# A change to a kernel

A Trainium2 kernel in Tile for eight cores. Each change is traced through the code before it is run; then its result is given, and at the end why.

## The inputs

From the reference program:

~~~python
kernel_name = 'mk_prb_d1_jaxref_r8_17d8d5'
_drawn_inputs = setup_float32
def setup_float32(seed: int=0):
    np.random.seed(seed)
    _w = jnp.asarray
    def _L0_attn_setup():
        import jax, jax.numpy as jnp
        import numpy as np
        D_MODEL = 128
        NUM_HEADS = 16
        D_HEAD = 64
        N_CTX = 256
        BATCH = 4
        NEG_INF = -10000000000.0
        key = jax.random.key(0)
        k1, k2, k3, k4, k5 = jax.random.split(key, 5)
        s = 1.0 / np.sqrt(D_MODEL).astype(np.float32)
        x = jax.random.normal(k1, (BATCH, N_CTX, D_MODEL), dtype=jnp.float32)
        W_K = jax.random.normal(k2, (NUM_HEADS, D_HEAD, D_MODEL), dtype=jnp.float32) * s
        W_Q = jax.random.normal(k3, (NUM_HEADS, D_HEAD, D_MODEL), dtype=jnp.float32) * s
        W_V = jax.random.normal(k4, (NUM_HEADS, D_HEAD, D_MODEL), dtype=jnp.float32) * s
        W_O = jax.random.normal(k5, (D_MODEL, NUM_HEADS * D_HEAD), dtype=jnp.float32) * s
        return {'x': x, 'W_K': W_K, 'W_Q': W_Q, 'W_V': W_V, 'W_O': W_O}
    _L0_attn_in = _L0_attn_setup()
    def _L0_ffn_setup():
        import jax, jax.numpy as jnp
        import numpy as np
        NUM_EXPERTS_TOTAL = 9
        TOP_K = 2
        key = jax.random.key(0)
        k0, k1, k2, k3, k4 = jax.random.split(key, 5)
        B, S, H, I = (2, 256, 128, 352)
        E = NUM_EXPERTS_TOTAL
        x = jax.random.normal(k0, (B, S, H), dtype=jnp.float32)
        Wr = jax.random.normal(k1, (H, E), dtype=jnp.float32) * 0.02
        Wg = jax.random.normal(k2, (E, H, I), dtype=jnp.float32) * 0.02
        Wu = jax.random.normal(k3, (E, H, I), dtype=jnp.float32) * 0.02
        Wd = jax.random.normal(k4, (E, I, H), dtype=jnp.float32) * 0.02
        return {'x': x, 'Wr': Wr, 'Wg': Wg, 'Wu': Wu, 'Wd': Wd}
    _L0_ffn_in = _L0_ffn_setup()
    _d = {'L0_attn_x': _L0_attn_in['x'], 'L0_attn_W_K': _L0_attn_in['W_K'], 'L0_attn_W_Q': _L0_attn_in['W_Q'], 'L0_attn_W_V': _L0_attn_in['W_V'], 'L0_attn_W_O': _L0_attn_in['W_O'], 'L0_ffn_Wr': _L0_ffn_in['Wr'], 'L0_ffn_Wg': _L0_ffn_in['Wg'], 'L0_ffn_Wu': _L0_ffn_in['Wu'], 'L0_ffn_Wd': _L0_ffn_in['Wd']}
    _x0 = _d['L0_attn_x']
    _d['L0_attn_x'] = jax.random.normal(jax.random.fold_in(jax.random.key(0), 1), (2, 1024, 128), dtype=_x0.dtype)
    del _x0
    return _d
def setup_float32(seed=0):
    import zlib
    import numpy as np
    out = dict(_drawn_inputs(seed))
    spreads = {}
    factors = {'L0_ffn_Wr': 8.0, 'L0_ffn_Wg': 8.0, 'L0_ffn_Wu': 8.0, 'L0_ffn_Wd': 8.0}
    for name, (base, spread) in spreads.items():
        noise = np.random.default_rng([zlib.crc32(name.encode()), seed]).standard_normal(out[name].shape)
        drawn = base * np.exp(spread * noise) if base else spread * noise
        out[name] = jnp.asarray(drawn.astype(out[name].dtype))
    for name, factor in factors.items():
        out[name] = (out[name] * factor).astype(out[name].dtype)
    return out
def setup_inputs():
    return {k: jnp.asarray(v).astype(jnp.bfloat16) for k, v in setup_float32(0).items()}
~~~

## The kernel

This version passes the check below.

~~~python
from contextlib import ExitStack
from concourse import bass, mybir
from concourse.libnrt import (
    PhysicalAddress,
    get_dma_mask_from_physical,
    logical_to_physical_core_id,
)
F32 = mybir.dt.float32
BF = mybir.dt.bfloat16
I32 = mybir.dt.int32
U32 = mybir.dt.uint32
AF = mybir.ActivationFunctionType
ALU = mybir.AluOpType
AX = mybir.AxisListType
ET = mybir.EngineType
CORES = 8
GROUP = 4
NE = 9
INTER = 352
N_PRE = 4
LAG = 2
DEPTH = 3
SCORE_BOUND4 = 236.0
def input_shard_spec():
    heads = ("core_b", "hbm")
    return {
        "L0_attn_x": ("core_a", None, None),
        "L0_attn_W_K": (heads, None, None),
        "L0_attn_W_Q": (heads, None, None),
        "L0_attn_W_V": (heads, None, None),
        "L0_attn_W_O": (None, heads),
    }
def _engines(src, dst, want, taken):
    free = get_dma_mask_from_physical(src, dst) & ~taken
    mine = [e for e in range(16) if free >> e & 1][:want]
    assert len(mine) == want
    return sum(1 << e for e in mine)
def _chip(arm):
    rank = arm.logical % CORES
    base = arm.logical - rank
    phys = [
        logical_to_physical_core_id((base + k) % 128, arm.node_id_4, trn_type="TRN2")
        for k in range(CORES)
    ]
    assert phys[rank] == arm.pa.phys
    return rank, phys
def kernel(tc, ins, outs):
    with tc.manual_schedule(engines={ET.PE, ET.Activation, ET.DVE, ET.Pool}):
        _body(tc, ins, outs)
def _body(tc, ins, outs):
    nc = tc.nc
    x, wk, wq, wv, wo = (ins["L0_attn_" + k] for k in ("x", "W_K", "W_Q", "W_V", "W_O"))
    wr, wg, wu, wd = (ins["L0_ffn_" + k] for k in ("Wr", "Wg", "Wu", "Wd"))
    out = outs[0]
    units = [("p", e, None) for e in range(NE)] + [
        ("q", e, e + 1 if e + 1 < NE else None) for e in range(0, NE, 2)
    ]
    cw_d = nc.dram_tensor("cw_d", [NE, 256], BF)
    with (
        tc.sbuf_pool(name="cst", bufs=1) as cst,
        tc.sbuf_pool(name="wrk", bufs=3) as wrk,
        tc.sbuf_pool(name="ptp", bufs=5) as ptp,
        tc.collective(
            replica_groups=[list(range(CORES))],
            shared_outs=[
                (recv := cst.tile([128, GROUP, 256], BF, name="recv"))[:],
                (gath := cst.tile([128, CORES, 256], BF, name="gath"))[:],
            ],
            sems=2,
        ) as cc,
        tc.psum_pool(name="ps_z", bufs=2) as ps_z,
    ):
        phase = ExitStack()
        ps_s = phase.enter_context(tc.psum_pool(name="ps_s", bufs=2))
        ps_m = phase.enter_context(tc.psum_pool(name="ps_m", bufs=2))
        xs = cst.tile([128, 8, 128], BF, name="xs")
        xflat = x[0]
        wqs = cst.tile([128, 2, 128], BF, name="wqs")
        wks = cst.tile([128, 2, 128], BF, name="wks")
        wvs = cst.tile([128, 2, 128], BF, name="wvs")
        wos = cst.tile([128, 256], BF, name="wos")
        def load_x(eng, h):
            eng.dma_start(
                out=xs[:, 4 * h : 4 * h + 4, :],
                in_=xflat[512 * h : 512 * h + 512, :].rearrange("(p t) d -> p t d", p=128),
            )
        def load_w(eng, s, w):
            eng.dma_start(out=s[:], in_=w.rearrange("(i j) h d -> (j h) i d", j=2))
        load_x(nc.sync, 0)
        load_w(nc.scalar, wqs, wq)
        load_w(nc.sync, wks, wk)
        load_x(nc.scalar, 1)
        load_w(nc.sync, wvs, wv)
        nc.sync.dma_start(out=wos[:], in_=wo[:, :])
        pid = nc.sync.partition_id()
        xm = cst.tile([128, 2, 128], BF, name="xm")
        nc.sync.dma_start(
            out=xm[:],
            in_=xflat[bass.ds((pid % GROUP) * 256, 256), :].rearrange("(p t) d -> p t d", p=128),
        )
        wrs = cst.tile([128, NE], BF, name="wrs")
        nc.sync.dma_start(out=wrs[:], in_=wr[:, :])
        wgs = cst.tile([128, NE, INTER], BF, name="wgs")
        nc.sync.dma_start(out=wgs[:], in_=wg.rearrange("e d i -> d e i"))
        wus = cst.tile([128, NE, INTER], BF, name="wus")
        nc.sync.dma_start(out=wus[:], in_=wu.rearrange("e d i -> d e i"))
        wds = cst.tile([128, NE, 3, 128], BF, name="wds")
        nc.sync.dma_start(
            out=wds[:, :, 0:2, :], in_=wd[:, 0:256, :].rearrange("e (p c) h -> p e c h", c=2)
        )
        nc.sync.dma_start(
            out=wds[0:96, :, 2, :], in_=wd[:, 256:352, :].rearrange("e p h -> p e h")
        )
        nc.scalar.preload_act_table_set("natural_log_exp_and_others")
        wtile = cst.tile([128, 512], BF, name="wtile")
        nc.vector.memset(wtile[:], 0.0)
        cwp = cst.tile([128, 2, 128], BF, name="cwp")
        nc.vector.memset(cwp[:], 0.0)
        ident = cst.tile([128, 128], BF, name="ident")
        nc.gpsimd.memset(ident[:], 1.0)
        nc.gpsimd.affine_select(
            out=ident[:], in_=ident[:], pattern=[[1, 128]], compare_op=ALU.is_equal,
            fill=0.0, base=0, channel_multiplier=-1,
        )
        eps = cst.tile([128, 1], F32, name="eps")
        nc.gpsimd.memset(eps[:], 1e-5)
        ones_b = cst.tile([128, 128], BF, name="ones_b")
        nc.gpsimd.memset(ones_b[:], 1.0 / 128.0)
        ones_f = cst.tile([128, 1], F32, name="ones_f")
        nc.gpsimd.memset(ones_f[:], 1.0)
        vaug = cst.tile([128, 8, 4, 65], BF, name="vaug")
        nc.gpsimd.memset(vaug[:, :, :, 64:65], 1.0)
        iota9 = cst.tile([128, NE], F32, name="iota9")
        nc.gpsimd.iota(iota9[:], pattern=[[1, NE]], base=0, channel_multiplier=0,
                       allow_small_or_imprecise_dtypes=True)
        def warm(n, size=512):
            wp = ps_z.tile([128, 512], F32, name="z")
            for _ in range(n):
                nc.tensor.matmul(wp[:, 0:size], lhsT=wtile[:, 0:128], rhs=wtile[:, 0:size], start=True, stop=True)
        wqkT = cst.tile([128, 2, 2, 128], BF, name="wqkT")
        wvoT = cst.tile([128, 2, 2, 128], BF, name="wvoT")
        wvT, woT = wvoT[:, 0], wvoT[:, 1]
        xnT = cst.tile([128, 1024], BF, name="xnT")
        st = cst.tile([128, 10, 6], F32, name="st")
        mv = cst.tile([128, 10, 2], F32, name="mv")
        rstd = cst.tile([128, 10], F32, name="rstd")
        xn = cst.tile([128, 8, 128], BF, name="xn")
        QT = cst.tile([128, 2, 1024], BF, name="QT")
        KT = cst.tile([128, 2, 1024], BF, name="KT")
        def stats(src, k0, k1, base):
            for t in range(k0, k1):
                nc.vector.bn_stats(st[:, t, :], src[:, t - base, :])
        def aggr(k0, k1):
            for t in range(k0, k1):
                nc.vector.bn_aggr(mv[:, t, :], st[:, t, :])
        def inv_std(k0, k1):
            nc.scalar.activation(rstd[:, k0:k1], mv[:, k0:k1, 1], AF.Ln, bias=eps[:])
            nc.scalar.activation(rstd[:, k0:k1], rstd[:, k0:k1], AF.Exp, scale=-0.5)
        def normed(eng, dst, src, k):
            eng.tensor_scalar(
                out=dst, in0=src, scalar1=mv[:, k, 0:1], scalar2=rstd[:, k : k + 1],
                op0=ALU.subtract, op1=ALU.mult,
            )
        def project(h, i, qk, eng, head=0, again=0):
            cols = slice(512 * h, 512 * h + 512)
            pp = ps_m.tile([128, 512], F32, name="m")
            for _ in range(1 + again):
                nc.tensor.matmul(pp[:], lhsT=wqkT[:, qk, i, :], rhs=xnT[:, cols], start=True, stop=True)
            dst = (QT, KT)[qk]
            if head:
                copy(eng, dst[:, i, 512 * h : 512 * h + head], pp[:, 0:head])
            copy(eng, dst[:, i, 512 * h + head : 512 * h + 512], pp[:, head:512])
        def copy(eng, dst, src):
            if eng is nc.scalar:
                eng.copy(dst, src)
            else:
                eng.tensor_copy(dst, src)
        def values(kb, eng, again=0):
            pp = ps_m.tile([128, 2, 256], F32, name="m")
            for u in [0] * again + [0, 1]:
                nc.tensor.matmul(
                    pp[:, u, :], lhsT=xnT[:, 128 * (kb + u) : 128 * (kb + u) + 128],
                    rhs=wvT.rearrange("p a b -> p (a b)"), start=True, stop=True,
                )
            copy(eng, vaug[:, kb : kb + 2, :, 0:64], pp[:].rearrange("p u (h d) -> p u h d", d=64))
        warm(4)
        pw = ps_m.tile([128, 2, 2, 128], F32, name="m")
        for k, w in enumerate((wqs, wks)):
            for i in range(2):
                nc.tensor.matmul(pw[:, k, i, :], lhsT=w[:, i, :], rhs=ident[:], start=True, stop=True)
            if k == 0:
                warm(2, 128)
        mm = ps_s.tile([128, 2, 512], F32, name="s")
        for i in range(2):
            for j in range(2):
                r = slice(64 * j, 64 * j + 64)
                nc.tensor.matmul(mm[:, j, 128 * i : 128 * i + 128], lhsT=wqs[r, i, :], rhs=wks[r, i, :],
                                 start=True, stop=True)
        stats(xs, 0, 4, 0)
        aggr(0, 4)
        inv_std(0, 4)
        nc.scalar.copy(wqkT[:], pw[:])
        mb = cst.tile([128, 2, 256], BF, name="mb")
        nc.scalar.copy(mb[:], mm[:, :, 0:256])
        stats(xs, 4, 7, 0)
        warm(2)
        warm(1, 256)
        pv = ps_m.tile([128, 2, 2, 128], F32, name="m")
        for i in range(2):
            nc.tensor.matmul(pv[:, 0, i, :], lhsT=wvs[:, i, :], rhs=ident[:], start=True, stop=True)
        for i in range(2):
            nc.tensor.matmul(pv[:, 1, i, :], lhsT=wos[:, 128 * i : 128 * i + 128], rhs=ident[:],
                             start=True, stop=True)
        normed(nc.gpsimd, xn[:, 3, :], xs[:, 3, :], 3)
        for t in range(3):
            normed(nc.vector, xn[:, t, :], xs[:, t, :], t)
        stats(xs, 7, 8, 0)
        aggr(4, 8)
        pts = [ps_z.tile([128, 256], F32, name="z") for _ in range(2)]
        for t in range(4):
            for u in range(2):
                nc.tensor.matmul(pts[u][:].rearrange("d (p t) -> d t p", t=4)[:, t, :], lhsT=xn[:, t, :],
                                 rhs=ident[:, 64 * u : 64 * u + 64], start=True, stop=True)
        nc.scalar.copy(xnT[:, 0:256], pts[0][:])
        nc.vector.tensor_copy(xnT[:, 256:512], pts[1][:])
        inv_std(4, 8)
        nc.vector.tensor_copy(wvoT[:], pv[:])
        for t in range(4, 6):
            normed(nc.gpsimd, xn[:, t, :], xs[:, t, :], t)
        project(0, 0, 0, nc.scalar)
        project(0, 0, 1, nc.vector, 128)
        for t in range(6, 8):
            normed(nc.vector, xn[:, t, :], xs[:, t, :], t)
        gg = ps_z.tile([128, 512], F32, name="z")
        for k in range(4):
            m_h = mb[:, k % 2, 128 * (k // 2) : 128 * (k // 2) + 128]
            nc.tensor.matmul(gg[:, 128 * k : 128 * k + 128], lhsT=m_h, rhs=m_h, start=True, stop=True)
        gsb = cst.tile([128, 512], BF, name="gsb")
        nc.scalar.copy(gsb[:], gg[:])
        warm(1)
        zn = cst.tile([128, 8, 256], BF, name="zn")
        zT = cst.tile([128, GROUP, 2, 256], BF, name="zT")
        op = cst.tile([128, GROUP, 2, 128], BF, name="op")
        def m_bank(shape, dtype):
            return ps_m.tile(shape, dtype, name="m")
        def project_a(c, bank=m_bank):
            pt = bank([128, 2, 256], BF)
            for u in range(2):
                for i in range(2):
                    nc.tensor.transpose(pt[:, i, 128 * u : 128 * u + 128],
                                        zn[:, 2 * c + u, 128 * i : 128 * i + 128], ident[:])
            nc.vector.tensor_copy(zT[:, c, :, :], pt[:])
        def project_b(c, bank=m_bank):
            po = bank([128, 2, 128], F32)
            for t in range(2):
                for i in range(2):
                    nc.tensor.matmul(
                        po[:, t, :],
                        lhsT=zT[:, c, i, :].rearrange("h (p t) -> h t p", t=2)[:, t, :],
                        rhs=woT[:, i, :], start=i == 0, stop=i == 1,
                    )
            nc.vector.tensor_copy(op[:, c, :, :], po[:])
        def scores(qg, hp, kb):
            q0 = max(512 * qg, 128 * kb)
            n = 512 * qg + 512 - q0
            sp = ps_s.tile([128, 2, 512], F32, name="s")
            for j in range(2):
                r = slice(64 * j, 64 * j + 64)
                nc.tensor.matmul(sp[:, j, 0:n], lhsT=KT[r, hp, 128 * kb : 128 * kb + 128],
                                 rhs=QT[r, hp, q0 : q0 + n], start=True, stop=True)
            pt = ptp.tile([128, 2, 512], BF, name="pt")
            nc.scalar.activation(pt[:, :, 0:n], sp[:, :, 0:n], AF.Exp, scale=0.125)
            if 128 * kb >= 512 * qg:
                nc.gpsimd.affine_select(
                    out=pt[:, :, 0:128], in_=pt[:, :, 0:128], pattern=[[0, 2], [1, 128]],
                    compare_op=ALU.is_ge, fill=0.0, base=0, channel_multiplier=-1,
                )
            return pt, q0
        zps = {}
        def weigh(qg, hp, kb, pt, q0):
            if kb == 0:
                zps[qg, hp] = [ps_z.tile([128, 2, 2, 65], F32, name="z") for _ in range(2)]
            zp = zps[qg, hp]
            for qt in range(q0 // 128, 4 * qg + 4):
                w = qt - 4 * qg
                for j in range(2):
                    nc.tensor.matmul(
                        zp[w // 2][:, w % 2, j, :],
                        lhsT=pt[:, j, 128 * qt - q0 : 128 * qt - q0 + 128],
                        rhs=vaug[:, kb, 2 * hp + j, :],
                        start=kb == 0 and w % 2 == 0 and j == 0,
                        stop=kb == qt and w % 2 == 1 and j == 1,
                        skip_group_check=True,
                    )
            if kb >= 4 * qg and kb % 2:
                v = kb % 4 // 2
                rs = wrk.tile([128, 2, 2, 1], F32, name="rs")
                nc.vector.reciprocal(rs[:], zp[v][:, :, :, 64:65])
                qt = 4 * qg + 2 * v
                nc.vector.tensor_tensor(
                    out=zn[:, qt : qt + 2, 128 * hp : 128 * hp + 128].rearrange("p a (j d) -> p a j d", d=64),
                    in0=zp[v][:, :, :, 0:64],
                    in1=rs[:].to_broadcast([128, 2, 2, 64]),
                    op=ALU.mult,
                )
        okf = cst.tile([1, 4], F32, name="okf")
        oki = cst.tile([1, 1], I32, name="oki")
        g4 = cst.tile([128, 4], F32, name="g4")
        gsq = cst.tile([128, 512], BF, name="gsq")
        def bound0():
            nc.gpsimd.tensor_tensor(out=gsq[:], in0=gsb[:], in1=gsb[:], op=ALU.mult)
        def bound1():
            nc.vector.tensor_reduce(out=g4[:], in_=gsq[:].rearrange("p (k c) -> p k c", k=4), axis=AX.X, op=ALU.add)
        def bound():
            g1 = ps_m.tile([128, 512], F32, name="m")
            nc.tensor.matmul(g1[0:1, 0:4], lhsT=ones_f[:], rhs=g4[:], start=True, stop=True)
            nc.vector.tensor_scalar(out=okf[:], in0=g1[0:1, 0:4], scalar1=SCORE_BOUND4, scalar2=None, op0=ALU.is_le)
            nc.vector.tensor_reduce(out=oki[:], in_=okf[:], axis=AX.X, op=ALU.min)
        def second_half():
            pt = ps_m.tile([128, 512], F32, name="m")
            for t in range(4):
                nc.tensor.matmul(pt[:].rearrange("d (p t) -> d t p", t=4)[:, t, :], lhsT=xn[:, 4 + t, :], rhs=ident[:],
                             start=True, stop=True)
            nc.vector.tensor_copy(xnT[:, 512:1024], pt[:])
        xmT = cst.tile([128, 2, 128], BF, name="xmT")
        wrh = cst.tile([128, 2, NE], BF, name="wrh")
        wrc = cst.tile([128, NE], F32, name="wrc")
        lg = cst.tile([128, 2, NE], F32, name="lg")
        mx = cst.tile([128, 2, 8], F32, name="mx")
        ix = cst.tile([128, 2, 8], U32, name="ix")
        ixf = cst.tile([128, 2, 2], F32, name="ixf")
        dl = cst.tile([128, 2, 1], F32, name="dl")
        w2 = cst.tile([128, 2, 2], F32, name="w2")
        ex = cst.tile([128, 2, 1], F32, name="ex")
        den = cst.tile([128, 2, 1], F32, name="den")
        cw = cst.tile([128, 2, NE], F32, name="cw")
        c2 = cst.tile([128, 2, NE], F32, name="c2")
        xnm = cst.tile([128, 2, 128], BF, name="xnm")
        xmn = cst.tile([128, 256], BF, name="xmn")
        cwT = cst.tile([128, 256], BF, name="cwT")
        cwb = cst.tile([128, NE, 256], BF, name="cwb")
        xe = cst.tile([128, NE, 256], BF, name="xe")
        def stats_m():
            stats(xm, 8, 10, 8)
            aggr(8, 10)
        def center():
            mu = ps_m.tile([128, NE], F32, name="m")
            nc.tensor.matmul(mu[:], lhsT=ones_b[:], rhs=wrs[:], start=True, stop=True)
            nc.vector.tensor_tensor(out=wrc[:], in0=wrs[:], in1=mu[:], op=ALU.subtract)
        def route0():
            pt = ps_m.tile([128, 2, 128], BF, name="m")
            for t in range(2):
                nc.tensor.transpose(pt[:, t, :], xm[:, t, :], ident[:])
            nc.vector.tensor_copy(wrh[:, 0, :], wrc[:])
            nc.vector.tensor_copy(xmT[:], pt[:])
            nc.vector.tensor_tensor(out=wrh[:, 1, :], in0=wrc[:], in1=wrh[:, 0, :], op=ALU.subtract)
        def route1b():
            for t in range(2):
                normed(nc.gpsimd, xnm[:, t, :], xm[:, t, :], 8 + t)
        def route1():
            lp = ps_m.tile([128, 2, NE], F32, name="m")
            for t in range(2):
                for k in range(2):
                    nc.tensor.matmul(lp[:, t, :], lhsT=xmT[:, t, :], rhs=wrh[:, k, :], start=k == 0, stop=k == 1)
            nc.vector.tensor_copy(lg[:], lp[:])
        def route2():
            for t in range(2):
                nc.vector.max(mx[:, t, :], lg[:, t, :])
            for t in range(2):
                nc.vector.max_index(ix[:, t, :], mx[:, t, :], lg[:, t, :])
            nc.vector.tensor_sub(dl[:], mx[:, :, 1:2], mx[:, :, 0:1])
            nc.vector.tensor_copy(ixf[:], ix[:, :, 0:2])
            nc.vector.tensor_mul(dl[:], dl[:], rstd[:, 8:10].rearrange("p (t o) -> p t o", o=1))
            nc.scalar.activation(ex[:], dl[:], AF.Exp)
        def route2b():
            nc.vector.tensor_scalar(out=den[:], in0=ex[:], scalar1=1.0, scalar2=None, op0=ALU.add)
            nc.vector.reciprocal(w2[:, :, 0:1], den[:])
            nc.vector.tensor_mul(w2[:, :, 1:2], ex[:], w2[:, :, 0:1])
            for t in range(2):
                for k, dst in ((0, cw), (1, c2)):
                    nc.gpsimd.tensor_scalar(out=dst[:, t, :], in0=iota9[:], scalar1=ixf[:, t, k : k + 1],
                                            scalar2=w2[:, t, k : k + 1], op0=ALU.is_equal, op1=ALU.mult)
            nc.gpsimd.tensor_add(cwp[:, :, 0:NE], cw[:], c2[:])
        def route3():
            pt = ps_m.tile([128, 2, 128], BF, name="m")
            for t in range(2):
                nc.tensor.transpose(pt[:, t, :], xnm[:, t, :], ident[:])
            nc.vector.tensor_copy(xmn[:], pt[:].rearrange("p a b -> p (a b)"))
        def route4():
            pt = ps_m.tile([128, 2, 128], BF, name="m")
            for t in range(2):
                nc.tensor.transpose(pt[:, t, :], cwp[:, t, :], ident[:])
            nc.vector.tensor_copy(cwT[0:NE, :], pt[0:NE].rearrange("p a b -> p (a b)"))
            nc.sync.dma_start(out=cw_d[:, :], in_=cwT[0:NE, :])
            nc.sync.dma_start(
                out=cwb[:], in_=cw_d[:, :].rearrange("(o e) t -> o e t", o=1).to_broadcast([128, NE, 256])
            )
        def gated(e0, e1):
            nc.gpsimd.tensor_tensor(
                out=xe[:, e0:e1, :], in0=cwb[:, e0:e1, :],
                in1=xmn[:].rearrange("p (o t) -> p o t", o=1).to_broadcast([128, e1 - e0, 256]), op=ALU.mult,
            )
        def cols(w, e, c):
            if c == 2:
                return w[:, e, 256:352]
            return w[:, e, 0:256].rearrange("d (p c) -> d c p", c=2)[:, c, :]
        def members(unit):
            kind, a, b = unit
            if kind == "p":
                return 128, [(a, 0), (a, 1)]
            return 96, [(a, 2)] + ([(b, 2)] if b is not None else [])
        def first(dst, unit, w, rhs):
            rows, mem = members(unit)
            for k, (e, c) in enumerate(mem):
                nc.tensor.matmul(dst[0:rows, 256 * k : 256 * k + 256], lhsT=cols(w, e, c), rhs=rhs(e),
                                 start=True, stop=True)
            return rows, 256 * len(mem)
        up = {}
        def upward(n_u):
            rows, mem = members(units[n_u])
            pu = ps_m.tile([128, 512], F32, name="m")
            _, n = first(pu, units[n_u], wus, lambda e: xmn[:])
            us = cst.tile([128, 512], BF, name="us%d" % n_u)
            e0, e1 = mem[0][0], mem[-1][0]
            if e0 == e1 and len(mem) == 2:
                g = cwb[0:rows, e0 : e0 + 1, :].to_broadcast([rows, 2, 256])
            else:
                g = cwb[0:rows, e0 : e1 + 1, :]
            nc.vector.tensor_tensor(
                out=us[0:rows, 0:n].rearrange("p (k t) -> p k t", t=256),
                in0=pu[0:rows, 0:n].rearrange("p (k t) -> p k t", t=256), in1=g, op=ALU.mult,
            )
            up[n_u] = us
        S, V = nc.scalar, nc.vector
        fill = {
            0: [lambda: values(0, V, 2), second_half],
            1: [lambda: values(2, S, 1), lambda: project(1, 0, 0, V, 0, 1)],
            2: [stats_m, center],
            3: [lambda: inv_std(8, 10), route0],
            4: [route1, bound0, route1b],
            5: [route2, lambda: project(1, 0, 1, V)],
            6: [route2b, lambda: values(4, V)],
            7: [lambda: values(6, V)],
            8: [lambda: project(0, 1, 0, V), route3],
            9: [lambda: project(0, 1, 1, V)],
            11: [route4],
            12: [lambda: project(1, 1, 0, V)],
            13: [bound1],
            14: [lambda: gated(2, 3)],
            15: [bound, lambda: project(1, 1, 1, V), lambda: gated(3, 4)],
            16: [lambda: project_a(0), lambda: gated(4, 6)],
            17: [lambda: project_b(0), lambda: upward(9), lambda: gated(6, 8)],
            18: [lambda: project_a(1), lambda: upward(10), lambda: gated(8, 9)],
            19: [lambda: project_b(1), lambda: upward(11)],
            20: [lambda: upward(12), lambda: gated(1, 2)],
            21: [lambda: upward(13), lambda: gated(0, 1)],
        }
        steps = [(qg, hp, kb) for hp in range(2) for qg in range(2) for kb in range(4 * qg + 4)]
        live = []
        for k, s in enumerate(steps):
            live.append(s + scores(*s))
            late = len(live) > LAG and 0 < live[0][2] < 4 * live[0][0]
            if late:
                weigh(*live.pop(0))
            for f in fill.get(k - 1, []):
                f()
            if len(live) > LAG:
                weigh(*live.pop(0))
        hid = {}
        order = [9, 10, 11, 12, 2, 3, 13, 4, 5, 6, 7, 8, 0, 1]
        def hidden(n_u, bank):
            unit = units[n_u]
            pg = bank()
            u_ap = up[n_u] if n_u in up else bank()
            rows, n = first(pg, unit, wgs, lambda e: xmn[:])
            if n_u not in up:
                first(u_ap, unit, wus, lambda e: xe[:, e, :])
            gs = wrk.tile([128, 512], BF, name="gs")
            nc.scalar.activation(gs[0:rows, 0:n], pg[0:rows, 0:n], AF.Silu)
            hid[n_u] = rows, n, gs, u_ap
        def mult(n_u):
            rows, n, gs, u_ap = hid[n_u]
            hs = cst.tile([128, 512], BF, name="hs%d" % n_u)
            nc.vector.tensor_tensor(out=hs[0:rows, 0:n], in0=gs[0:rows, 0:n], in1=u_ap[0:rows, 0:n], op=ALU.mult)
            hid[n_u] = hs
        def bank(shape=(128, 512), dtype=F32):
            return ps_g.tile(list(shape), dtype, name="g")
        weigh(*live.pop(0))
        phase.close()
        phase = ExitStack()
        ps_g = phase.enter_context(tc.psum_pool(name="ps_g", bufs=6))
        hidden(order[0], bank)
        weigh(*live.pop(0))
        project_a(2, bank)
        hidden(order[1], bank)
        project_b(2, bank)
        project_a(3, bank)
        mult(order[0])
        hidden(order[2], bank)
        project_b(3, bank)
        hidden(order[3], bank)
        warm(2)
        for k in range(1, N_PRE):
            mult(order[k])
        ok = nc.values_load(oki[0:1, 0:1], min_val=0, max_val=1)
        with tc.If(ok < 1):
            causal = cst.tile([128, 1920], F32, name="causal")
            nc.gpsimd.memset(causal[:], 3.0e38)
            nc.gpsimd.affine_select(
                out=causal[:], in_=causal[:], pattern=[[-1, 1920]], compare_op=ALU.is_ge,
                fill=-3.0e38, base=896, channel_multiplier=1,
            )
            with tc.For_i(0, 8, 1) as qt:
                qc = cst.tile([128, 2, 128], BF, name="qc")
                nc.vector.tensor_copy(qc[:], QT[:, :, bass.ds(qt * 128, 128)])
                for hh in range(4):
                    r = slice(64 * (hh % 2), 64 * (hh % 2) + 64)
                    sc = cst.tile([128, 1024], F32, name="sc")
                    for k0 in range(0, 1024, 512):
                        sp = bank()
                        nc.tensor.matmul(sp[:], lhsT=qc[r, hh // 2, :],
                                         rhs=KT[r, hh // 2, k0 : k0 + 512], start=True, stop=True)
                        nc.vector.tensor_tensor(out=sc[:, k0 : k0 + 512], in0=sp[:],
                                                in1=causal[:, bass.ds(qt * (-128) + (896 + k0), 512)], op=ALU.min)
                    mxr = cst.tile([128, 1], F32, name="mxr")
                    nc.vector.reduce_max(mxr[:], sc[:], axis=AX.X)
                    nc.vector.tensor_scalar(out=sc[:], in0=sc[:], scalar1=mxr[:], scalar2=-3.0e38,
                                            op0=ALU.subtract, op1=ALU.max)
                    pb = cst.tile([128, 1024], BF, name="pb")
                    rsum = cst.tile([128, 1], F32, name="rsum")
                    nc.scalar.activation(pb[:], sc[:], AF.Exp, scale=0.125, accum_out=rsum[:])
                    rin = cst.tile([128, 1], F32, name="rin")
                    nc.vector.reciprocal(rin[:], rsum[:])
                    pT = cst.tile([128, 8, 128], BF, name="pT")
                    tp = bank([128, 8, 128], BF)
                    for kb in range(8):
                        nc.tensor.transpose(tp[:, kb, :], pb[:, 128 * kb : 128 * kb + 128], ident[:])
                    nc.vector.tensor_copy(pT[:], tp[:])
                    zz = ps_z.tile([128, 64], F32, name="z")
                    for kb in range(8):
                        nc.tensor.matmul(zz[:], lhsT=pT[:, kb, :], rhs=vaug[:, kb, hh, 0:64],
                                         start=kb == 0, stop=kb == 7)
                    nc.vector.tensor_scalar(out=zn[:, bass.ds(qt, 1), 64 * hh : 64 * hh + 64],
                                            in0=zz[:].rearrange("p (o d) -> p o d", o=1), scalar1=rin[:],
                                            scalar2=None, op0=ALU.mult)
            for c in range(GROUP):
                project_a(c, bank)
                project_b(c, bank)
            nc.scalar.preload_act_table_set("silu_and_others")
        for arm in tc.SwitchCoreId([ET.Pool], n=512):
            rank, phys = _chip(arm)
            b = rank // GROUP
            taken, sends = 0, []
            for c in range(GROUP):
                dst = phys[GROUP * b + c]
                m = _engines(phys[rank], dst, 4, taken)
                taken |= m
                pa = PhysicalAddress.from_phys(dst)
                sends.append(bass.RemoteDMATransfer(
                    dma_engine_mask=m, srcs=[op[:, c, :, :].rearrange("p t d -> p (t d)")],
                    dsts=[bass.Dst(recv[:, rank % GROUP, :], rid=arm.pa.rid, pnc=pa.pnc, write_sem=cc.sems[0].sem)],
                ))
            cc.remote_dma_fused(sends)
        cc.wait_inc(cc.sems[0], 16, acquire=[recv[:]])
        acc = ps_z.tile([128, 2, 128], F32, name="z")
        racc = cst.tile([128, 2, 128], F32, name="racc")
        rows2 = racc[:].rearrange("p t d -> p (t d)")
        nc.gpsimd.tensor_add(rows2, recv[:, 0, :], recv[:, 1, :])
        nc.gpsimd.tensor_add(rows2, rows2, recv[:, 2, :])
        nc.gpsimd.tensor_add(rows2, rows2, recv[:, 3, :])
        nc.gpsimd.tensor_add(racc[:], racc[:], xm[:])
        def down(idx):
            rows, mem = members(units[order[idx]])
            hs = hid[order[idx]]
            for k, (e, c) in enumerate(mem):
                for t in range(2):
                    nc.tensor.matmul(
                        acc[:, t, :], lhsT=hs[0:rows, 256 * k + 128 * t : 256 * k + 128 * t + 128],
                        rhs=wds[0:rows, e, c, :], start=idx == 0 and k == 0 and t == 0,
                        stop=idx == len(order) - 1 and k == len(mem) - 1, skip_group_check=True,
                    )
        for k in range(N_PRE, len(order)):
            hidden(order[k], bank)
            if k > N_PRE:
                mult(order[k - 1])
            for idx in range(0 if k == N_PRE else k - DEPTH, k - DEPTH + 1):
                down(idx)
        mult(order[-1])
        for k in range(len(order) - DEPTH, len(order)):
            down(k)
        res = cst.tile([128, 256], BF, name="res")
        nc.vector.tensor_tensor(out=res[:].rearrange("p (t d) -> p t d", t=2), in0=acc[:], in1=racc[:], op=ALU.add)
        phase.close()
        for arm in tc.SwitchCoreId([ET.Pool, ET.SP], n=512):
            rank, phys = _chip(arm)
            masks = [get_dma_mask_from_physical(p, phys[0]) for p in phys]
            pa = PhysicalAddress.from_phys(phys[0])
            cc.remote_dma(gath[:, rank, :], res[:], remote_sem=cc.sems[1], pid=pa.pnc,
                          routing_id=arm.pa.rid, dma_engine_mask=masks[rank])
            if rank == 0:
                cc.wait_inc(cc.sems[1], sum(bin(m).count("1") for m in masks), acquire=[gath[:]])
                nc.sync.dma_start(
                    out=out.rearrange("b (c p t) d -> p (b c) (t d)", c=GROUP, t=2), in_=gath[:]
                )
~~~

## The check

Each version is built for the chip and then run in the instruction-level simulator with its race detector on. The run must end, and the outputs must be finite and agree with the reference within bounds. A version can fail by a data race, a semaphore race, a deadlock, NaN or inf, wrong values, a read of memory that it has not written, or a refusal by the build. The simulator fills memory that was never written with NaN and refuses most reads of bytes that still belong to an earlier tile. Tile gives a tile its slot at its first write; tiles of one tag take their slots in the order in which the code first writes them, while other ready work may be reordered; a deadlock over slots is found when the kernel is built.

## Change 1, to the kernel above

~~~diff
--- before.py
+++ after.py
@@ -17,7 +17,7 @@
 GROUP = 4
 NE = 9
 INTER = 352
-N_PRE = 4
+N_PRE = 5
 LAG = 2
 DEPTH = 3
 SCORE_BOUND4 = 236.0
@@ -440,26 +440,26 @@
             4: [route1, bound0, route1b],
             5: [route2, lambda: project(1, 0, 1, V)],
             6: [route2b, lambda: values(4, V)],
-            7: [lambda: values(6, V)],
-            8: [lambda: project(0, 1, 0, V), route3],
-            9: [lambda: project(0, 1, 1, V)],
+            7: [lambda: project(0, 1, 0, V)],
+            8: [lambda: project(0, 1, 1, V)],
+            9: [lambda: values(6, V), route3],
             11: [route4],
             12: [lambda: project(1, 1, 0, V)],
             13: [bound1],
-            14: [lambda: gated(2, 3)],
-            15: [bound, lambda: project(1, 1, 1, V), lambda: gated(3, 4)],
-            16: [lambda: project_a(0), lambda: gated(4, 6)],
-            17: [lambda: project_b(0), lambda: upward(9), lambda: gated(6, 8)],
-            18: [lambda: project_a(1), lambda: upward(10), lambda: gated(8, 9)],
-            19: [lambda: project_b(1), lambda: upward(11)],
-            20: [lambda: upward(12), lambda: gated(1, 2)],
-            21: [lambda: upward(13), lambda: gated(0, 1)],
+            15: [lambda: project(1, 1, 1, V)],
+            16: [lambda: project_a(0), bound, lambda: gated(2, 4)],
+            17: [lambda: project_b(0), lambda: gated(4, 6)],
+            18: [lambda: project_a(1), lambda: gated(6, 8)],
+            19: [lambda: project_b(1), lambda: gated(8, 9)],
+            20: [lambda: upward(9)],
+            21: [lambda: upward(10)],
         }
         steps = [(qg, hp, kb) for hp in range(2) for qg in range(2) for kb in range(4 * qg + 4)]
         live = []
         for k, s in enumerate(steps):
             live.append(s + scores(*s))
-            late = len(live) > LAG and 0 < live[0][2] < 4 * live[0][0]
+            late = len(live) > LAG and (
+                0 < live[0][2] < 4 * live[0][0] or live[0][2] == 4 * live[0][0] + 3)
             if late:
                 weigh(*live.pop(0))
             for f in fill.get(k - 1, []):
@@ -467,7 +467,7 @@
             if len(live) > LAG:
                 weigh(*live.pop(0))
         hid = {}
-        order = [9, 10, 11, 12, 2, 3, 13, 4, 5, 6, 7, 8, 0, 1]
+        order = [9, 10, 2, 3, 4, 5, 11, 6, 7, 12, 8, 13, 0, 1]
         def hidden(n_u, bank):
             unit = units[n_u]
             pg = bank()
@@ -485,23 +485,36 @@
             hid[n_u] = hs
         def bank(shape=(128, 512), dtype=F32):
             return ps_g.tile(list(shape), dtype, name="g")
+        def down(idx):
+            rows, mem = members(units[order[idx]])
+            hs = hid[order[idx]]
+            for k, (e, c) in enumerate(mem):
+                for t in range(2):
+                    nc.tensor.matmul(
+                        acc[:, t, :], lhsT=hs[0:rows, 256 * k + 128 * t : 256 * k + 128 * t + 128],
+                        rhs=wds[0:rows, e, c, :], start=idx == 0 and k == 0 and t == 0,
+                        stop=idx == len(order) - 1 and k == len(mem) - 1, skip_group_check=True,
+                    )
         weigh(*live.pop(0))
         phase.close()
         phase = ExitStack()
         ps_g = phase.enter_context(tc.psum_pool(name="ps_g", bufs=6))
+        project_a(2, bank)
+        weigh(*live.pop(0))
+        gated(0, 2)
         hidden(order[0], bank)
-        weigh(*live.pop(0))
-        project_a(2, bank)
-        hidden(order[1], bank)
         project_b(2, bank)
         project_a(3, bank)
+        hidden(order[1], bank)
         mult(order[0])
-        hidden(order[2], bank)
         project_b(3, bank)
-        hidden(order[3], bank)
-        warm(2)
-        for k in range(1, N_PRE):
-            mult(order[k])
+        acc = ps_z.tile([128, 2, 128], F32, name="z")
+        for k in range(2, N_PRE):
+            hidden(order[k], bank)
+            mult(order[k - 1])
+            if k >= DEPTH:
+                down(k - DEPTH)
+        mult(order[N_PRE - 1])
         ok = nc.values_load(oki[0:1, 0:1], min_val=0, max_val=1)
         with tc.If(ok < 1):
             causal = cst.tile([128, 1920], F32, name="causal")
@@ -562,29 +575,17 @@
                 ))
             cc.remote_dma_fused(sends)
         cc.wait_inc(cc.sems[0], 16, acquire=[recv[:]])
-        acc = ps_z.tile([128, 2, 128], F32, name="z")
         racc = cst.tile([128, 2, 128], F32, name="racc")
         rows2 = racc[:].rearrange("p t d -> p (t d)")
         nc.gpsimd.tensor_add(rows2, recv[:, 0, :], recv[:, 1, :])
         nc.gpsimd.tensor_add(rows2, rows2, recv[:, 2, :])
         nc.gpsimd.tensor_add(rows2, rows2, recv[:, 3, :])
         nc.gpsimd.tensor_add(racc[:], racc[:], xm[:])
-        def down(idx):
-            rows, mem = members(units[order[idx]])
-            hs = hid[order[idx]]
-            for k, (e, c) in enumerate(mem):
-                for t in range(2):
-                    nc.tensor.matmul(
-                        acc[:, t, :], lhsT=hs[0:rows, 256 * k + 128 * t : 256 * k + 128 * t + 128],
-                        rhs=wds[0:rows, e, c, :], start=idx == 0 and k == 0 and t == 0,
-                        stop=idx == len(order) - 1 and k == len(mem) - 1, skip_group_check=True,
-                    )
         for k in range(N_PRE, len(order)):
             hidden(order[k], bank)
             if k > N_PRE:
                 mult(order[k - 1])
-            for idx in range(0 if k == N_PRE else k - DEPTH, k - DEPTH + 1):
-                down(idx)
+            down(k - DEPTH)
         mult(order[-1])
         for k in range(len(order) - DEPTH, len(order)):
             down(k)
~~~

### Trace

1. Hunks in order.
- `N_PRE` goes from 4 to 5: the trip counts of the loops around the `If`.
- `fill`: `values(6, V)` moves from key 7 to 9. `project(0,1,0)` moves to 7, `project(0,1,1)` to 8, `route3` to 9 and `bound` to 16. The gated ranges are recut. `upward` stays only for 9 and 10, at 20 and 21. PSUM tag `m`, SBUF `vaug`, `QT`, `KT`, `xmn`, `xe`.
- `late` gains `live[0][2] == 4 * live[0][0] + 3`: the place of the last weigh of each group, tag `z`.
- `order` is permuted.
- `down` is defined earlier. `project_a(2)` precedes `hidden(order[0])`. `gated(0, 2)` is added. `acc` is taken from `ps_z` before the `If`, with two `down` calls there. `warm(2)` is removed.
- After the `If`: the old `acc` and `down` are removed, and the loop calls `down(k - DEPTH)` once.

2. Pop schedule. `steps` has 24 entries: 0-3 (hp0,qg0), 4-11 (hp0,qg1), 12-15 (hp1,qg0), 16-23 (hp1,qg1). Could the new clause pop twice? After the append `len(live)` is 3; an early pop leaves 2, so the second `if len(live) > LAG` fails. Iteration k pops step k-2 exactly once. Steps 3, 11, 15 and 23 satisfy the new clause; 3, 11, 15 pop at k=5, 13, 17 before the fills, and 23 pops after the loop.

3. Does every weigh find its values? Fill key f runs in iteration f+1, after that iteration's scores. `values(0)` runs at k=1 and step 0 is weighed at k=2. `values(2)` runs at k=2, step 2 is weighed at k=4 and step 3 at k=5. `values(4)` runs at k=7, step 8 is weighed at k=10. `values(6)` now runs at k=10; step 10 (kb=6) is weighed at k=12 and step 11 at k=13. The moved writer still precedes its readers, and it reads `xnT[:, 768:1024]`, filled by `second_half` at k=1.

4. Do the scores find `QT` and `KT`? For hp1, half 0, Q is written at k=8 and K at k=9; the first use is `scores` at k=12. For hp1, half 1, Q is written at k=13 with first use at k=16. `project(1,1,1)` runs at k=16, and kb=4 is step 20. The hp0 writers are unchanged.

5. Router chain. `route1b` at k=5 writes `xnm`; `route3` at k=10 writes `xmn`; `route4` at k=12 writes `cwb` by DMA. The first `gated(2, 4)` is at k=17, so both inputs have earlier writers. `bound1` at k=14 writes `g4`, `bound` at k=17 reads it and writes `oki`, well before `values_load`.

6. Is `xe` complete for the three units that left `up`? The gated ranges are 2-4, 4-6, 6-8, 8-9 in the fills and 0-2 after the loop, so e = 0..8 is covered once. Units 11 (e 4,5), 12 (6,7) and 13 (8) now take `u_ap = bank()` and `first(u_ap, unit, wus, lambda e: xe[:, e, :])`. With `cols(w, e, 2)` the stationary is [128, 96], writing 96 rows and 512, 512, 256 columns of fp32: one bank each. The gate is applied before the product rather than after, as units 2-8 already do; bf16 rounding alone changes. Units 0 and 1 at the end of `order` read the slices written by `gated(0, 2)`, which is a Pool instruction on SBUF operands only, as the Trainium skill's PSUM page demands.

7. `upward(9)` at k=21 and `upward(10)` at k=22 use `cwb[0:96, 0:2]` and `[2:4]`. Both are in `up` before `hidden`. In `mult`, `gs` and `us` both start at partition 0, so the two SBUF inputs share a quadrant.

8. `zn` readiness. `project_a(0)` at k=17 needs rows 0,1 of hp1, finished by step 13 at k=15. `project_a(1)` at k=19 needs step 15, weighed at k=17. After the loop `live` holds 22 and 23. `project_a(2)` reads `zn` 4,5, completed by step 21 (kb=5, v=0) at k=23. `project_a(3)` reads 6,7 and stands after the weigh of 23.

9. Does each `down` find its `hs`? `mult(order[0])` precedes the loop. k=2: hidden 2, mult 1. k=3: hidden 3, mult 2, `down(0)`. k=4: hidden 4, mult 3, `down(1)`. Then mult 4. After the `If`, k=5: hidden 5, `down(2)`, no mult since 4 is done. k=6: hidden 6, mult 5, `down(3)`. k=13: hidden 13, mult 12, `down(10)`. Tail: mult 13, `down` 11, 12, 13. Each index 0..13 occurs once in order, and `order` lists each of the 14 units once. `acc` is assigned before the first call of the closure.

10. Accumulation flags. `start` is true only for idx 0, k 0, t 0; it clears the bank's bits over all four quadrants since M is 128. The t=1 columns then overwrite on first touch and add later, as the PSUM page of the Trainium skill describes. Nothing else may start in that bank: is this so during the `If`?

11. `acc` now lives across the `If`, whose body does `zz = ps_z.tile([128, 64], F32, name="z")` four times per trip with `start=kb == 0`. `ps_z` has 2 slots. The pair of (1,1) is released by the normalisations in the weighs of steps 21 and 23, both coded before `down(0)`, so `acc` gets one slot. Each `zz` needs another slot, and its `tensor_scalar` read ends it before the next. Slots come from those that are free, so all `zz` can use the second bank and `acc`'s bits stay untouched. A strictly rotating allocator would place the second `zz` behind `acc` and deadlock; slots drawn from a free pool do not.

12. `ps_g` with 6 slots. Before the `If`, tiles come as a(2), pg9, b(2), a(3), pg10, b(3), then pairs for units 2, 3, 4. At most two pairs wait for a mult, four slots. All are consumed by `mult(order[N_PRE - 1])` before the `If`, so the body's `bank()` calls find room. `gs` has 3 slots; at most two are pending.

13. Engine order cycles? PE issues project_a(2), weigh 23, hidden 9 and so on; every wait of PE, DVE, ACT and Pool points at an instruction earlier in the code, `gated(0, 2)` included. `down(0)` on PE waits for mult 0 on DVE, whose inputs are coded earlier. No cycle. The removed `warm(2)` had no reader. SBUF shrinks by three `us` tiles; PSUM stays 2+6 banks.

14. Remote parts keep their count of 16 and their buffers; `op` is written by the same calls before the sends.

15. Weighing. No missing writer, double count or semaphore change is found. The riskiest access is `acc` held open in `ps_z` over the fallback's `zz` tiles; `ps_z` having `bufs=2` with each `zz` read before the next closes it. Residual doubt lies in slot handling inside the loop. The forecast is a pass.

Verdict before the run: it passes the check (chance of passing: 84 in 100).

### Result

The version deadlocked.

~~~text
concourse.bass_interp.DeadlockException: Deadlock detected!
Tile z_875 (needed by I-829, BassTileConditionalBlock from kernel.py::519) is waiting for a slot of tag 'z' (without tag= or offset=, a tile's tag is its name) of pool 'ps_z' (bufs=2); only 1 of that tag's slots is held (by z_774), but this control-flow block can't start until as many are free as its body uses.
If the tiles on a line above must be live at the same time, raise bufs= for their tag or give some of them another tag.
Core 0, ins I-1042, BassTileSwitchBlock from kernel.py::563 deadlocked waiting for instruction I-1004, InstTensorCopy from kernel.py::262 to complete in instruction I-1042
Core 0, ins I-1042, BassTileSwitchBlock from kernel.py::563 deadlocked waiting for instruction I-1016, InstTensorCopy from kernel.py::262 to complete in instruction I-1042
Core 0, ins I-1042, BassTileSwitchBlock from kernel.py::563 deadlocked waiting for instruction I-829, BassTileConditionalBlock from kernel.py::519 to start in instruction I-1042
Core 0, ins I-1555, InstRemoteWaitInc from kernel.py::577 deadlocked waiting for instruction I-1048, InstRemoteDMAHostgenTriggerAnt from kernel.py::576 to start in instruction I-1555
Core 0, ins I-1555, InstRemoteWaitInc from kernel.py::577 deadlocked waiting for instruction I-1325, InstRemoteDMAHostgenTriggerAnt from kernel.py::576 to start in instruction I-1555
Co
~~~

## Trying a fix

The message says that the conditional block I-829 cannot start: its body's tile z_875 needs tag 'z' of `ps_z`, and the block waits until as many slots are free as its body uses. One of the two slots is held by z_774, so the body must need both. z_774 is likely `acc`: the change creates it before the `If` and opens it with `down(0)`, while its last matmul is coded after the `If`. The body's only `z` tiles are the four `zz` of a trip. Step 11 lets them share the second bank, but the block asks for its slots at entry. I-1042 then waits for I-829, and I-1555 for the send I-1048; the text is cut after that. A repair can free the body from tag `z`. Moving `acc` back would undo the early `down` calls. Taking `zz` from `bank` works, since `mult(order[N_PRE - 1])` releases the last `g` tile first.

~~~diff
--- before.py
+++ after.py
@@ -550,5 +550,5 @@
                         nc.tensor.transpose(tp[:, kb, :], pb[:, 128 * kb : 128 * kb + 128], ident[:])
                     nc.vector.tensor_copy(pT[:], tp[:])
-                    zz = ps_z.tile([128, 64], F32, name="z")
+                    zz = bank([128, 64])
                     for kb in range(8):
                         nc.tensor.matmul(zz[:], lhsT=pT[:, kb, :], rhs=vaug[:, kb, hh, 0:64],
~~~

With `zz` under tag `g`, the body takes no `z` slot, so the block starts while `acc` holds one. All six `g` slots are free there after the last `mult`, and `zz` fits one bank, so PSUM stays at 2+6 banks. The fallback's `start` then never falls in the bank of `acc`. The body's `sp`, `tp` and `zz` are each read before the next need. The remaining risk is a later fault hidden by the deadlock, such as rounding or a race. Chance of passing: 88 in 100.

The patched version passed the check.

The run confirms that moving `zz` to `ps_g` removes the wait over tag `z`, and that no other check fails; the patched version was not run on a chip. It does not show which branch of `tc.If(ok < 1)` ran. The patch cures the fault for the check and keeps the early `acc` and `down` calls. It gives up the separate pool for `zz`, which now shares six slots with `sp` and `tp`. No other line of the body takes tag `z`.

## Why change 1 failed

The deciding rule is in the message: a control-flow block "can't start until as many are free as its body uses". Slots are counted for the whole body at entry, so tiles that could follow each other through one slot may still count for more. Before the change `acc` was first written after the `If`, and the attention pairs had been read by then, so both slots of `ps_z` could become free.

On a chip. The build stops while the instructions are being ordered, so no program exists and nothing reaches a chip.

The trace in hindsight. Step 11 reached the right place and closed it wrongly: "Slots come from those that are free, so all `zz` can use the second bank". It assumed that a block needs slots only tile by tile as its body runs, and named a deadlock only for a rotating allocator. What the block needs free in `ps_z` at its entry was never asked.

Step 13's "No cycle" is false too, since it compared engine orders and left out the wait of the block itself for a slot. Step 15 rested its pass on the same closure. Step 12 did ask whether `ps_g` was empty before the block; the same question put to `ps_z` gives one slot held out of two. The pop schedule of step 2, the `xe` ranges of step 6 and the `down` indices of step 9 hold on recount.

To carry over. When a tile's first write is moved ahead of a `tc.If` or another control-flow block whose body does not use that tile, while its last use stays behind the block, count the slots of its tag that the body uses and require that many free at block entry, not merely one at a time inside it.
